# A change to a kernel

A Trainium2 kernel in Tile. Each change is traced through the code before it is run; then its result is given, and at the end why.

## The inputs

The reference program's inputs, by name, type and shape:

~~~text
x: float32 [1, 2048, 256]
ctx_1024: float32 [1, 1601, 256]
mask_Bx1xSxS2_bf0: bool [1, 1, 2048, 1601]
g_xattn: float32 [2]
g_ffn: float32 [2]
L0_xattn_wq_w: float32 [256, 256]
L0_xattn_wq_b: float32 [256]
L0_xattn_wk_w: float32 [256, 256]
L0_xattn_wk_b: float32 [256]
L0_xattn_wv_w: float32 [256, 256]
L0_xattn_wv_b: float32 [256]
L0_xattn_wo_w: float32 [256, 256]
L0_xattn_wo_b: float32 [256]
L0_xattn_ln_g: float32 [256]
L0_xattn_ln_b: float32 [256]
L0_ffn_w_gate: int32 [768, 256]
L0_ffn_w_up: int32 [768, 256]
L0_ffn_w_down: int32 [256, 768]
L1_xattn_Wq: float32 [256, 256]
L1_xattn_bq: float32 [256]
L1_xattn_Wk: float32 [256, 256]
L1_xattn_bk: float32 [256]
L1_xattn_Wv: float32 [256, 256]
L1_xattn_bv: float32 [256]
L1_xattn_Wo: float32 [256, 256]
L1_xattn_bo: float32 [256]
L1_ffn_gate_w: float32 [64, 256]
L1_ffn_gate_bias: float32 [64]
L1_ffn_Wg: float32 [64, 176, 256]
L1_ffn_Wu: float32 [64, 176, 256]
L1_ffn_Wd: float32 [64, 256, 176]
L1_ffn_Sg: float32 [352, 256]
L1_ffn_Su: float32 [352, 256]
L1_ffn_Sd: float32 [256, 352]
~~~

## The kernel

This version passes the check below. Parts that the changes do not touch are left out, as marked.

~~~python
from contextlib import ExitStack
import concourse.bass as bass
import concourse.tile as tile
from concourse import mybir
from concourse._compat import with_exitstack
F32 = mybir.dt.float32
I32 = mybir.dt.int32
U32 = mybir.dt.uint32
U8 = mybir.dt.uint8
AF = mybir.ActivationFunctionType
ALU = mybir.AluOpType
AX = mybir.AxisListType
PSUM = bass.MemoryType.PSUM
DRAM = bass.MemoryType.DRAM
P = 128
T = 2048
NK = 1601
D = 256
H = 16
HD = 16
TB = 512
NTB = T // TB
# ... lines 23 to 28 stand in the diff
E = 64
NG = 8
TOPG = 4
I = 176
SI = 2 * I
# ... lines 34 to 37 left out
SCH = [(0, P), (P, P), (2 * P, SI - 2 * P)]
# ... lines 39 to 44 left out
def bc(ap, axis, n):
    x = ap.unsqueeze(axis)
    shape = list(x.shape)
    shape[axis] = n
    return x.to_broadcast(shape)
@with_exitstack
def flamingo_kernel(ctx: ExitStack, tc: tile.TileContext, a: dict, out: bass.AP):
    nc = tc.nc
    cp = ctx.enter_context(tc.tile_pool(name="cp", bufs=1, side="left"))
    small = ctx.enter_context(tc.tile_pool(name="small", bufs=4, side="left"))
    dram = ctx.enter_context(tc.tile_pool(name="dram", bufs=1, space=DRAM))
    consts = cp.tile([P, C_ALL], F32, name="consts")
    rows = cp.tile([P, R_ALL], F32, name="rows")
    cols = cp.tile([P, 10], F32, name="cols")
    xres = cp.tile([P, T // P, D], F32, name="xres")
    pen = cp.tile([P, T // P], F32, name="pen")
    th = cp.tile([P, 4], F32, name="th")
    wgate = cp.tile([P, 2, E], F32, name="wgate")
    swg = cp.tile([P, 2, SI], F32, name="swg")
    swu = cp.tile([P, 2, SI], F32, name="swu")
    swd = cp.tile([P, len(SCH), D], F32, name="swd")
    ids = cp.tile([P, NJ, P], I32, name="ids")
    rws = cp.tile([P, NJ, P], F32, name="rws")
    tes = cp.tile([1, P], I32, name="tes")
    count = cp.tile([1, 1], I32, name="count")
    nc.sync.dma_start(consts, a["consts"])
    nc.sync.dma_start(cols, a["cols"])
    nc.scalar.dma_start(rows, a["rows"].partition_broadcast(P))
    ident = consts[:, C_ID : C_ID + P]
# ... lines 74 to 80 stand in the diff
    def blk(tb):
        return slice(4 * tb, 4 * tb + 4)
    def toks(tb):
        return slice(tb * TB, (tb + 1) * TB)
    def layernorm_pieces(src, dst, table=False):
        g = src.shape[1]
# ... lines 87 to 90 left out
        def spread(i0):
            for i in range(i0, i0 + 2):
                nc.vector.bn_stats(st[:, i, :], src[:, i, :])
                nc.vector.bn_aggr(mv[:, i, :], st[:, i, :])
        def apply():
# ... lines 96 to 99 left out
            if table:
                nc.scalar.activation(t, v, AF.Sqrt)
                nc.vector.reciprocal(y, t)
                steps = 1
            else:
                nc.vector.tensor_scalar(t.bitcast(I32), v.bitcast(I32), 1, None, ALU.logical_shift_right)
                nc.vector.tensor_scalar(y.bitcast(I32), t.bitcast(I32), -1.0, float(0x5F3759DF), ALU.mult, ALU.add)
                steps = 3
            nc.vector.tensor_scalar(v, v, -0.5, None, ALU.mult)
            for i in range(steps):
                nc.vector.tensor_mul(t, y, y)
                nc.vector.tensor_mul(t, t, v)
                nc.vector.scalar_tensor_tensor(rstd if i == steps - 1 else y, t, 1.5, y, ALU.add, ALU.mult)
            if table:
                for i in range(g):
                    nc.vector.tensor_scalar(
                        dst[:, i, :], src[:, i, :], mv[:, i, 0:1], rstd[:, i : i + 1], ALU.subtract, ALU.mult
                    )
            else:
                nc.vector.scalar_tensor_tensor(shift, mv[:, :, 0], -1.0, rstd, ALU.mult, ALU.mult)
        def write(i0):
            for i in range(i0, i0 + 2):
                nc.scalar.activation(
# ... lines 123 to 132 stand in the diff
        g = src.shape[1]
        for i in range(g):
            nc.tensor.transpose(ps[:, i * P : (i + 1) * P], src[:, i, k * P : (k + 1) * P], ident)
        if k == 0 and not both:
            nc.vector.tensor_copy(dst[:, k, :], ps[:, : g * P])
        else:
            nc.scalar.copy(dst[:, k, :], ps[:, : g * P])
    def transpose_block(src, dst, psum):
        for k in range(2):
            transpose_half(src, dst, psum, k)
    xtab = dram.tile([T + P, D], F32, name="xtab")
    lists = dram.tile([(E + 1) * T, 2], F32, name="lists")
    sums = [dram.tile([T + P, D], F32, name=f"sums{j}") for j in range(2)]
    ebase = cp.tile([P, E], F32, name="ebase")
# ... lines 147 to 157 left out
    def init_lists(init):
# ... lines 159 to 168 left out
        )
        nc.scalar.dma_start(xtab[T:, :], nothing)
        nc.scalar.dma_start(sums[0][T:, :], nothing)
        nc.scalar.dma_start(sums[1].rearrange("(n p) d -> p n d", p=P), bc(nothing, 1, T // P + 1))
    def route(n0, g, away, pool, psum, paced):
        def tile_(shape, name, dtype=F32):
            return pool.tile(
                [P, g, *shape], dtype, tag=name, name=name, bufs=2 if name in ("slot", "pair", "w8", "rec8") else 1
            )
        st = {}
        def choose():
            sc = st["sc"] = tile_([E], "sc")
            nc.vector.tensor_scalar_add(sc, away, 1.0)
            nc.vector.reciprocal(sc, sc)
            choice = st["choice"] = tile_([E], "choice")
            nc.vector.scalar_tensor_tensor(choice, sc, -1e30, bc(row(R_GB, E), 1, g), ALU.max, ALU.add)
# ... lines 185 to 187 left out
        def best(i):
            for f in range(NG):
                nc.vector.max(st["top"][:, i, f, :], st["choice"][:, i, f * 8 : (f + 1) * 8])
        def groups():
# ... lines 192 to 194 left out
            ahead = st["ahead"] = tile_([NG, NG], "ahead")
            tie = tile_([NG, NG], "tie")
            other, own = bc(gs, 2, NG), bc(gs, 3, NG)
# ... lines 198 to 201 left out
        def mask():
# ... lines 203 to 208 left out
        def eight():
            masked = st["masked"]
            rest = tile_([E], "rest")
# ... lines 212 to 219 left out
        def before():
# ... lines 221 to 228 left out
        def places():
            place = st["place"]
            nc.vector.tensor_mul(place, place, taken[:, slice(n0, n0 + g), :])
            at = st["at"] = tile_([8], "at")
            for i in range(g):
                nc.vector.max(at[:, i, :], place[:, i, :])
            slot = st["slot"] = tile_([8], "slot", I32)
            nc.vector.tensor_scalar(slot, at, -1.0, None, ALU.add)
            pair = st["pair"] = tile_([8, 2], "pair")
# ... lines 238 to 244 left out
        def same():
            eq = st["same"] = tile_([8, E], "same")
            nc.vector.tensor_tensor(eq, bc(st["place"], 2, 8), bc(st["at"], 3, E), ALU.is_equal)
        def own():
            nc.vector.tensor_mul(st["same"], st["same"], bc(st["w"], 2, 8))
        def sort():
            w8 = st["w8"] = tile_([8], "w8")
            nc.vector.reduce_sum(w8, st["same"], axis=AX.X)
        def weights():
# ... lines 254 to 256 left out
            rec = tile_([], "rec8")
# ... lines 258 to 260 left out
            if not paced:
                nc.vector.tensor_mul(st["pair"][:, :, :, 1], st["w8"], bc(rec, 2, 8))
        def put(i, ks):
            for k in ks:
                if paced:
                    nc.scalar.activation(
                        st["pair"][:, i, k, 1:2], st["w8"][:, i, k : k + 1], AF.Copy, scale=st["rec"][:, i : i + 1]
                    )
                ins = nc.gpsimd.indirect_dma_start(
                    out=lists,
                    out_offset=bass.IndirectOffsetOnAxis(ap=st["slot"][:, i, k : k + 1].bitcast(U32), axis=0),
                    in_=st["pair"][:, i, k, :],
                    in_offset=None,
                )
# ... lines 275 to 291 stand in the diff
        return main + [(1, lambda i=i: put(i, range(8))) for i in range(g)], []
# ... lines 293 to 303 stand in the diff
        ) as psA:
            wq0 = wA.tile([P, 2, D], F32, name="wq0")
            wo0 = wA.tile([P, 2, D], F32, name="wo0")
            kvm = wA.tile([P, 2, P], F32, name="kvm")
# ... lines 308 to 310 left out
            def psum():
                return psA.tile([P, TB], F32, tag="ps", name="ps")
            with tc.tile_pool(name="kv", bufs=1, side="left") as kv, tc.tile_pool(
                name="psKV", bufs=1, space=PSUM
            ) as psKV:
                cT = kv.tile([P, 2, NK], F32, name="cT")
                wkv0 = kv.tile([P, 2, 2 * D], F32, name="wkv0")
                wk1 = kv.tile([P, 2, NQ * P], F32, name="wk1")
# ... lines 319 to 324 left out
                nc.sync.dma_start(wk1, a["wk1"].rearrange("(k p) o -> p k o", p=P))
                for tb in range(NTB):
                    nc.sync.dma_start(
                        xres[:, blk(tb), :], a["x"][toks(tb), :].rearrange("(n p) d -> p n d", p=P)
# ... lines 329 to 341 stand in the diff
                    nc.gpsimd.dma_start(
                        mk[:, :, :NK], a["mask"][toks(tb), :].rearrange("(n p) s -> p n s", p=P)
                    )
                    anym = small.tile([P, 4], F32, tag="anym")
                    nc.vector.tensor_reduce(anym, mk.bitcast(I32), axis=AX.X, op=ALU.max)
                    nc.vector.tensor_scalar(anym, anym, 0.0, SENTINEL, ALU.not_equal, ALU.mult)
                    nc.vector.tensor_scalar(pen[:, blk(tb)], anym, 1e10, None, ALU.mult)
                ktv = [psKV.tile([P, P], F32, name=f"ktv{h}") for h in range(2)]
                def ktv_step(t):
                    ks = KT[t][1]
                    for h in range(2):
                        nc.tensor.matmul(
                            ktv[h],
                            kv0[:ks, t, h * P : (h + 1) * P],
# ... lines 356 to 379 left out
                for h in range(2):
                    nc.vector.scalar_tensor_tensor(kvm[:, h, :], ktv[h], 0.25, blkmask, ALU.mult, ALU.mult)
                for q in range(NQ):
                    for k0, ks in KCH:
                        ps = psum()
                        for k in range(2):
                            nc.tensor.matmul(
                                ps[:, :ks],
                                wk1[:, k, q * P : (q + 1) * P],
                                cT[:, k, k0 : k0 + ks],
                                start=(k == 0),
                                stop=(k == 1),
                            )
# ... lines 393 to 398 stand in the diff
                    nc.vector.tensor_scalar(w, wi, 1.0 / 127.0, None, ALU.mult)
            with tc.tile_pool(name="bA", bufs=2, side="left") as bA:
                init_lists(bA)
                xn0 = [None] * NTB
                xnT0 = [None] * NTB
                def project(tb):
                    qT = bA.tile([P, 2, TB], F32, tag="qT", name="qT")
                    cxT = bA.tile([P, 2, TB], F32, tag="cxT", name="cxT")
                    for h in range(2):
                        ps = psum()
                        for k in range(2):
                            nc.tensor.matmul(
                                ps,
                                wq0[:, k, h * P : (h + 1) * P],
                                xnT0[tb][:, k, :],
                                start=(k == 0),
                                stop=(k == 1),
                            )
                        nc.scalar.activation(qT[:, h, :], ps, AF.Identity, bias=bq0[:, h : h + 1])
                    for h in range(2):
                        ps = psum()
                        nc.tensor.matmul(ps, kvm[:, h, :], qT[:, h, :], start=True, stop=True)
                        nc.scalar.copy(cxT[:, h, :], ps)
                    return cxT
# ... lines 423 to 446 left out
                def norm2(tb):
                    xn = bA.tile([P, 4, D], F32, tag="yA", name="xn2")
                    layernorm(xres[:, blk(tb), :], xn)
                    xnT = bA.tile([P, 2, TB], F32, tag="xnT", name="xnT2", bufs=3)
                    transpose_block(xn, xnT, psum)
                    return xnT
                def gate_up(xnT):
                    hT = []
                    for c in range(NHC):
                        pg, pu = psum(), psum()
# ... lines 457 to 467 left out
                def down(tb, hT):
                    for i in range(4):
                        ps = psum()
                        for c in range(NHC):
                            nc.tensor.matmul(
                                ps[:, :D],
                                hT[c][:, i * P : (i + 1) * P],
                                wd[:, c, :],
                                start=(c == 0),
                                stop=(c == NHC - 1),
                            )
                        n = 4 * tb + i
                        nc.vector.scalar_tensor_tensor(
                            xres[:, n, :], ps[:, :D], th[:, 1:2], xres[:, n, :], ALU.mult, ALU.add
                        )
# ... lines 483 to 485 left out
                    xnT0[tb] = bA.tile([P, 2, TB], F32, tag="xnT", name="xnT0", bufs=3)
# ... lines 487 to 491 left out
                for tb in range(NTB):
                    nxt = norm2(tb + 1) if tb + 1 < NTB else None
                    down(tb, gate_up(xnT2))
                    xnT2 = nxt
        cp2 = ctx.enter_context(tc.tile_pool(name="cp2", bufs=1, side="left"))
        xnT4 = cp2.tile([P, 2, T], F32, name="xnT4")
        with tc.tile_pool(name="bB", bufs=2, side="left") as bB, tc.tile_pool(
            name="psS", bufs=3, space=PSUM
        ) as psS, tc.tile_pool(name="psM", bufs=2, space=PSUM) as psM, tc.tile_pool(
            name="psV", bufs=1, space=PSUM
        ) as psV, tc.manual_schedule(engines={nc.tensor.engine, nc.vector.engine, nc.scalar.engine, nc.sync.engine}):
            def psm():
                return psS.tile([P, TB], F32, tag="pss", name="psm")
            def pair():
                return psM.tile([P, 2, TB], F32, tag="psm2", name="psm2")
# ... lines 507 to 530 stand in the diff
                    return t[:, q, :], lambda x: x
                return (
                    t[:, 2 * (q % 2) : 2 * (q % 2) + 2, part_of(u, 0)[1]],
                    lambda x: x.rearrange("p (h n) -> p h n", h=2),
                )
            class Max:
                def __init__(self, u, qT):
                    self.u, self.qT = u, qT
# ... lines 539 to 548 stand in the diff
                        KTa[r, q, k0 : k0 + ks],
                        start=True,
                        stop=True,
                    )
                def half(self, j0):
                    group = self.groups[0]
# ... lines 555 to 577 stand in the diff
                def alone(self):
                    for j0 in (0, 2):
                        job, reduce = self.half(j0)
                        job(j0)
                        job(j0 + 1)
                        reduce()
                def finish(self):
                    qm = bB.tile([P, TB], F32, tag="qm", name="qm")
                    def reduce():
                        nc.vector.reduce_max(
                            self.pad.rearrange("p i (j r) -> p i j r", r=32)[:, :, :, HD], self.part, axis=AX.X
                        )
                    def turn():
                        ps = psm()
                        for i in range(4):
# ... lines 593 to 599 stand in the diff
                    ps = psm()
                    for i in range(4):
                        nc.tensor.matmul(
                            ps[:, 4 * i : 4 * i + 4], av[:, i * P : (i + 1) * P], sel[:, 0:P:32], start=True, stop=True
                        )
                    nc.vector.reciprocal(rec, ps[:, :16].rearrange("p (i j) -> p i j", j=4))
                wide = bB.tile([P, 4, 4, 32], F32, tag="wide", name="wide", bufs=1)
                def widen():
                    nc.scalar.copy(wide, bc(rec, 3, 32))
                def scale():
                    ps = psm()
                    for i in range(4):
# ... lines 612 to 638 stand in the diff
                these = slice(n0 * P, (n0 + g) * P)
                def gate():
                    ps = psm()
                    for i in range(g):
                        n = n0 + i
                        for k in range(2):
                            nc.tensor.matmul(
                                ps[:, i * E : (i + 1) * E],
                                xnT4[:, k, n * P : (n + 1) * P],
                                wgate[:, k, :],
                                start=(k == 0),
                                stop=(k == 1),
                            )
                    nc.scalar.activation(
# ... lines 653 to 661 stand in the diff
                    (3, gate),
                ]
# ... lines 664 to 689 stand in the diff
                        )
                    def add():
                        nc.vector.scalar_tensor_tensor(
                            o[0][:, i, :], ps[:, :D], th[:, 3:4], xres[:, 4 * tb + i, :], ALU.mult, ALU.add
                        )
# ... lines 695 to 705 stand in the diff
                    cnt = bB.tile([P, E], F32, name="cnt", bufs=1)
                    nc.vector.tensor_sub(cnt, carry, ebase)
                    ps = psm()
                    nc.tensor.matmul(ps[:E, :P], cnt, ones, start=True, stop=True)
                    nt = st["nt"] = bB.tile([E, P], F32, name="nt", bufs=1)
                    nc.vector.tensor_scalar(nt, ps[:E, :P], 0.0, None, ALU.is_gt)
                    for j in range(1, T // S):
                        nc.vector.scalar_tensor_tensor(nt, ps[:E, :P], float(j * S * P), nt, ALU.is_gt, ALU.add)
                def experts():
                    notafter = bB.tile([E, E], F32, name="notafter", bufs=1)
                    nc.vector.tensor_add(notafter, earlier[:E, :E], ident[:E, :E])
                    ps = psm()
                    nc.tensor.matmul(ps[:, :E], st["nt"], notafter, start=True, stop=True)
                    upto = bB.tile([P, E], F32, name="upto", bufs=1)
                    nc.vector.tensor_copy(upto, ps[:, :E])
                    nc.vector.tensor_copy(count, upto[0:1, E - 1 : E])
                    done = bB.tile([P, E], F32, name="done", bufs=1)
                    nc.vector.tensor_scalar(done, upto, pidx, None, ALU.is_le)
                    te = st["te"] = bB.tile([P, 1], F32, name="te", bufs=1)
                    nc.vector.reduce_sum(te, done, axis=AX.X)
                    nc.vector.tensor_mul(done, done, upto)
                    first = bB.tile([P, 1], F32, name="first", bufs=1)
                    nc.vector.reduce_max(first, done, axis=AX.X)
                    at = bB.tile([P, 1], F32, name="at1", bufs=1)
                    nc.vector.tensor_sub(at, pidx, first)
                    nc.vector.scalar_tensor_tensor(at, te, float(T // S), at, ALU.mult, ALU.add)
                    ati = lists_at["ati"] = bB.tile([P, 1], I32, name="ati", bufs=1)
                    nc.vector.tensor_scalar(ati, at, float(E * T // S), None, ALU.min)
                    nc.vector.tensor_scalar(te, te, float(E - 1), None, ALU.min)
                def turn():
                    ps = psm()
                    nc.tensor.transpose(ps[:1, :P], st["te"], ident)
                    nc.vector.tensor_copy(tes, ps[:1, :P])
                return [(1, numbers), (1, experts), (1, turn)]
            lists_at = {}
            def read_lists():
# ... lines 742 to 749 left out
                def turn(j, c, dst):
                    ps = psm()
                    nc.tensor.transpose(ps[:, :P], gotv[:, j, :, c], ident)
                    nc.vector.tensor_copy(dst[:, j, :], ps[:, :P])
                return [
                    lambda j=j, c=c, dst=dst: turn(j, c, dst) for c, dst in ((0, ids), (1, rws)) for j in range(NJ)
                ]
# ... lines 757 to 773 stand in the diff
                ahead.alone()
            atTs = {}
            class Chain:
                def __init__(self):
                    self.pieces, self.since = [], -99
                def add(self, pieces):
# ... lines 780 to 805 stand in the diff
            def weighted(u, t, es, half):
                ks = KT[t][1]
                if t == 0 and half == 0:
                    pvs[u] = psV.tile([P, TB], F32, tag="pv", name="pv")
                cs = slice(half * TB // 2, (half + 1) * TB // 2)
                for j in range(4):
                    nc.tensor.matmul(
                        pvs[u][32 * j : 32 * j + 32, cs],
                        Va[:ks, t, 4 * part_of(u, half)[0] + j, :],
                        es[j][:ks, cs],
                        start=(t == 0 and half == 0),
                        stop=(t == NKT - 1 and half == 1),
                    )
# ... lines 819 to 825 stand in the diff
                    if tb < NTB - 1 and q == NQ - 1:
                        give(tb, range(4), True)
                    elif tb == NTB - 1 and q % 2 == 1:
                        give(tb, range(q - 1, q + 1), q < NQ - 1)
            def give(tb, tiles, paced):
                n0 = 4 * tb + tiles[0]
                away, rest = norm4(n0, len(tiles))
                rest = finish_block(tb, atTs[tb], tiles) + rest
                for i in range(0, len(tiles), 2):
                    main, later = route(n0 + i, 2, away[:, i : i + 2, :], bB, psm, paced)
                    rest += main + ([(1, lambda x=later: puts.add(x))] if later else [])
                norms.add([(0, lambda: giving.add(rest))])
# ... lines 838 to 847 stand in the diff
                tb, q = divmod(u, NQ)
                for t in range(NKT):
                    if t == 6 and q == 1 and tb + 1 < NTB:
                        asking.add(block_queries(tb + 1))
                    if ahead is not None and not ahead.groups:
                        qms[u + 1], last = ahead.finish()
                        maxima.add(last)
                        ahead = None
# ... lines 856 to 889 stand in the diff
                for _ in range(between.get(n, 0)):
                    step()
            assert not puts.pieces
            while steps or late is not None:
                step()
            for piece in read_lists():
                piece()
    wE = ctx.enter_context(tc.tile_pool(name="wE", bufs=6, side="right"))
    bE = ctx.enter_context(tc.tile_pool(name="bE", bufs=3, side="left"))
# ... lines 899 to 902 left out
    tiles = {}
# ... lines 904 to 911 left out
        for name, c0, i0, n in (("Wg", 0, 0, I), ("Wu", I, IA, I - IA), ("Wu", 2 * I - IA, 0, IA)):
# ... lines 913 to 930 left out
    def turn(t, xg):
        ps = fixed("pxt", t, 2, lambda n: psX.tile([P, 2, S], F32, tag="px", name=n))
# ... lines 933 to 938 left out
    def up(t, xT, wgu):
        pab = fixed("pab", t, 2, lambda n: psAB.tile([P, 2, S], F32, tag="pab", name=n))
        pc = fixed("pc", t, 2, lambda n: psC.tile([P, S], F32, tag="pc", name=n))
        for dst, c0, n in ((pab[:IA, 0, :], 0, IA), (pc, IA, P), (pab[:IA, 1, :], 2 * I - IA, IA)):
            for k in range(2):
                nc.tensor.matmul(dst, wgu[:, k, c0 : c0 + n], xT[:, k, :], start=(k == 0), stop=(k == 1))
        h = fixed("hE", t, 3, lambda n: bE.tile([P, 2, S], F32, name=n, bufs=1))
        s = fixed("sE", t, 3, lambda n: bE.tile([P, 2, S], F32, name=n, bufs=1))
        IC = I - IA
        nc.scalar.activation(s[:IA, 0, :], pab[:IA, 0, :], AF.Silu)
        nc.scalar.activation(s[:IC, 1, :], pc[:IC], AF.Silu)
        nc.vector.tensor_mul(h[:IA, 0, :], s[:IA, 0, :], pab[:IA, 1, :])
        nc.vector.tensor_mul(h[:IC, 1, :], s[:IC, 1, :], pc[IC:])
        return h
    def down(t, h, wd):
        py = fixed("py", t, 2, lambda n: psY.tile([P, NJ, D], F32, tag="py", name=n))
        for j in range(NJ):
            for c, n in enumerate((IA, I - IA)):
                nc.tensor.matmul(
                    py[:, j, :], h[:n, c, j * P : (j + 1) * P], wd[:n, c, :], start=(c == 0), stop=(c == 1)
                )
        y = fixed("yE", t, 3, lambda n: bE.tile([P, NJ, D], F32, name=n, bufs=1))
        for j in range(NJ):
            nc.vector.tensor_scalar(y[:, j, :], py[:, j, :], rws[:, j, t : t + 1], None, ALU.mult)
            nc.gpsimd.indirect_dma_start(
                out=sums[j],
                out_offset=bass.IndirectOffsetOnAxis(ap=ids[:, j, t : t + 1].bitcast(U32), axis=0),
                in_=y[:, j, :],
                in_offset=None,
                compute_op=ALU.add,
            )
    n = nc.values_load(count, min_val=0, max_val=NT)
    with tc.manual_schedule(), ExitStack() as ifs:
        ws, xgs, xTs, hs = {}, {}, {}, {}
# ... lines 973 to 984 left out
    parts = [bE.tile([P, 2, 4, D], F32, tag="oF", name="oF", bufs=NTB) for _ in range(NTB)]
    with tc.manual_schedule(engines={nc.vector.engine, nc.scalar.engine, nc.sync.engine}):
        for tb in range(NTB):
# ... lines 988 to 991 left out
        for tb in range(NTB):
# ... lines 993 to 996 left out
def _layouts(x):
# ... lines 998 to 1033 left out
    cols = np.concatenate(
# ... lines 1035 to 1041 left out
    wo1 = np.zeros((H, 32, D), f)
# ... lines 1043 to 1086 left out
~~~

## The check

Each version is built for the chip and then run in the instruction-level simulator with its race detector on. The run must end, and the outputs must be finite and agree with the reference within bounds. A version can fail by a data race, a semaphore race, a deadlock, NaN or inf, wrong values, a read of memory that it has not written, or a refusal by the build. The simulator fills memory that was never written with NaN and refuses most reads of bytes that still belong to an earlier tile. Tile gives a tile its slot at its first write; tiles of one tag take their slots in the order in which the code first writes them, while other ready work may be reordered; a deadlock over slots is found when the kernel is built.

## Change 1, to the kernel above

~~~diff
--- before.py
+++ after.py
@@ -23,6 +23,7 @@
 NQ = 4
 KT = [(i * P, min(P, NK - i * P)) for i in range((NK + P - 1) // P)]
 NKT = len(KT)
+TAIL = NK - 3 * TB
 KCH = [(0, 512), (512, 512), (1024, 512), (1536, NK - 1536)]
 HID = 768
 NHC = HID // P
@@ -74,7 +75,8 @@
     blkmask = consts[:, C_BLK : C_BLK + P]
     sel = consts[:, C_SEL : C_SEL + P]
     tri = consts[:, C_TRI : C_TRI + NG * NG].rearrange("p (g f) -> p g f", f=NG)
-    bq0, bqp, bkp = cols[:, 0:2], cols[:, 2:6], cols[:, 6:10]
+    bq0, bkp = cols[:, 0:2], cols[:, 6:10]
+    bq1 = cp.tile([P, 2], F32, name="bq1")
     nc.scalar.activation(th, rows[:, R_G : R_G + 4], AF.Tanh)
     def row(start, n=D):
         return rows[:, start : start + n]
@@ -123,10 +125,10 @@
                     dst[:, i, :], src[:, i, :], AF.Identity, bias=shift[:, i : i + 1], scale=rstd[:, i : i + 1]
                 )
         pairs = range(0, g, 2)
-        pieces = [*[(1, lambda i=i: spread(i)) for i in pairs], (1, apply)]
+        pieces = [*[(1, lambda i=i: spread(i), 1.2) for i in pairs], (1, apply, 1.9)]
         return pieces if table else [*pieces, *[(1 if i else 2, lambda i=i: write(i)) for i in pairs]]
     def layernorm(src, dst):
-        for _, piece in layernorm_pieces(src, dst, True):
+        for _, piece, *_ in layernorm_pieces(src, dst, True):
             piece()
     def transpose_half(src, dst, psum, k, both=False):
         ps = psum()
@@ -275,17 +277,17 @@
                 tc.declare_no_dep(ins.ins, group="put", reason="slots are distinct")
                 tc.add_to_no_dep_group("put", ins.ins)
         main = [
-            (2, choose),
-            *[(1, lambda i=i: best(i)) for i in range(g)],
-            (1, groups),
-            (1, mask),
-            (1, eight),
-            (2, before),
-            (1, places),
-            (1, same),
-            (2, own),
-            (2, sort),
-            (2, weights),
+            (2, choose, 1.6),
+            *[(1, lambda i=i: best(i), 0.7) for i in range(g)],
+            (1, groups, 1.4),
+            (1, mask, 1.0),
+            (1, eight, 1.6),
+            (2, before, 0.9),
+            (1, places, 0.5),
+            (1, same, 1.2),
+            (2, own, 1.2),
+            (2, sort, 1.2),
+            (2, weights, 0.6),
         ]
         if paced:
             return main, [(2, lambda i=i, k=k: put(i, [k])) for i in range(g) for k in range(8)]
@@ -293,11 +295,12 @@
     with tc.tile_pool(name="att", bufs=1, side="right") as att:
         KTa = att.tile([P, NQ, NK], F32, name="KTa")
         Va = att.tile([P, NKT, H, 32], F32, name="Va")
-        wq1 = att.tile([P, 2, NQ * P], F32, name="wq1")
-        wo1 = att.tile([P, NQ, D], F32, name="wo1")
+        wq1 = att.tile([P, 2, D], F32, name="wq1")
+        wo1 = att.tile([P, 2, D], F32, name="wo1")
+        KTt = att.tile([P, NQ, 2 * TAIL], F32, name="KTt")
         maxpad = [att.tile([P, 4, P], F32, name=f"maxpad{i}") for i in range(2)]
         nc.gpsimd.memset(Va, 1.0)
-        for m in maxpad:
+        for m in [*maxpad, KTt]:
             nc.gpsimd.memset(m, 0.0)
         with tc.tile_pool(name="wA", bufs=1, side="left") as wA, tc.tile_pool(
             name="psA", bufs=6, space=PSUM
@@ -329,13 +332,23 @@
                     )
                 nc.sync.dma_start(wq0, a["wq0"].rearrange("(k p) o -> p k o", p=P))
                 nc.sync.dma_start(wo0, a["wo0"].rearrange("(k p) o -> p k o", p=P))
-                nc.sync.dma_start(wq1, a["wq1"].rearrange("(k p) o -> p k o", p=P))
-                nc.sync.dma_start(wo1, a["wo1"].rearrange("(q p) o -> p q o", p=P))
                 nc.sync.dma_start(wgate, a["wgate"].rearrange("(k p) o -> p k o", p=P))
                 nc.sync.dma_start(swg, a["Sg"].rearrange("(k p) i -> p k i", p=P))
                 nc.sync.dma_start(swu, a["Su"].rearrange("(k p) i -> p k i", p=P))
                 for c, (i0, n) in enumerate(SCH):
                     nc.sync.dma_start(swd[:n, c, :], a["Sd"][i0 : i0 + n, :])
+                for k in range(2):
+                    nc.sync.dma_start(
+                        wq1[:, k, :].rearrange("p (h r) -> p h r", r=HD),
+                        a["wq1"][k * P : (k + 1) * P, :].rearrange("p (h r) -> p h r", r=32)[:, :, :HD],
+                    )
+                for n in range(P // HD):
+                    nc.sync.dma_start(
+                        bq1[n * HD : (n + 1) * HD, :], a["cols"][n % 4 * 32 : n % 4 * 32 + HD, 2 + n // 4 : 6 : 2]
+                    )
+                for h in range(H):
+                    k, n = divmod(h, P // HD)
+                    nc.sync.dma_start(wo1[n * HD : (n + 1) * HD, k, :], a["wo1"][32 * h : 32 * h + HD, :])
                 for tb in range(NTB):
                     mk = kv.tile([P, 4, 1604], U8, tag="mk", name="mk", bufs=1)
                     nc.gpsimd.memset(mk[:, :, NK:1604], 0)
@@ -393,6 +406,9 @@
                         nc.scalar.activation(
                             KTa[:, q, k0 : k0 + ks], ps[:, :ks], AF.Identity, bias=bkp[:, q : q + 1]
                         )
+                for j in range(4):
+                    r = slice(32 * j, 32 * j + 32)
+                    nc.scalar.copy(KTt[r, :, j % 2 * TAIL : (j % 2 + 1) * TAIL], KTa[r, :, 3 * TB :])
                 for name, w, n in (("wg", wg, HID), ("wu", wu, HID), ("wd", wd, D)):
                     wi = kv.tile(list(w.shape), I32, tag="wi", name="wi", bufs=1)
                     nc.scalar.dma_start(wi, a[name].rearrange("(k p) o -> p k o", p=P))
@@ -507,24 +523,32 @@
             def queries(tb, qT):
                 xn = bB.tile([P, 4, D], F32, tag="xnB", name="xnB")
                 xnT = bB.tile([P, 2, TB], F32, tag="xnTB", name="xnTB", bufs=1)
-                def project(q):
+                qc = bB.tile([P, 2, TB], F32, tag="qc", name="qc", bufs=1)
+                def project(c):
                     ps = psm()
                     for k in range(2):
                         nc.tensor.matmul(
-                            ps, wq1[:, k, q * P : (q + 1) * P], xnT[:, k, :], start=(k == 0), stop=(k == 1)
-                        )
-                    nc.scalar.activation(qT[:, q, :], ps, AF.Identity, bias=bqp[:, q : q + 1])
+                            ps, wq1[:, k, c * P : (c + 1) * P], xnT[:, k, :], start=(k == 0), stop=(k == 1)
+                        )
+                    nc.scalar.activation(qc[:, c, :], ps, AF.Identity, bias=bq1[:, c : c + 1])
+                    for n in range(P // HD):
+                        q, j = divmod(c * P // HD + n, 4)
+                        nc.sync.dma_start(qT[32 * j : 32 * j + HD, q, :], qc[n * HD : (n + 1) * HD, c, :])
                 return [
                     *layernorm_pieces(xres[:, blk(tb), :], xn),
                     (2, lambda: transpose_half(xn, xnT, psm, 0, True)),
                     (2, lambda: transpose_half(xn, xnT, psm, 1, True)),
-                    *[(3 if q == 0 else 2, lambda q=q: project(q)) for q in range(NQ)],
+                    *[(3 if c == 0 else 2, lambda c=c: project(c)) for c in range(2)],
                 ]
             def part_of(u, half):
                 tb, q = divmod(u, NQ)
                 if tb < NTB - 1:
                     return q, slice(half * TB // 2, (half + 1) * TB // 2)
                 return 2 * (q % 2) + half, slice(q // 2 * TB // 2, (q // 2 + 1) * TB // 2)
+            def parts(u):
+                if u // NQ < NTB - 1:
+                    return [(u % NQ, slice(0, TB), slice(0, TB))]
+                return [(*part_of(u, h), slice(h * TB // 2, (h + 1) * TB // 2)) for h in range(2)]
             def of_unit(u, t):
                 tb, q = divmod(u, NQ)
                 if tb < NTB - 1:
@@ -539,10 +563,12 @@
                     self.pad = maxpad[u % 2]
                     self.part = bB.tile([P, 4, 4, 4], F32, tag="part", name="part")
                     self.groups = [(i, c) for i in range(4) for c in range(3)] + [None]
+                def at(self, i):
+                    q, cs = part_of(self.u, i // 2)
+                    return q, cs.start + i % 2 * P
                 def mm(self, out, i, j, k0, ks):
                     r = slice(32 * j, 32 * j + 32)
-                    q, cs = part_of(self.u, i // 2)
-                    n0 = cs.start + i % 2 * P
+                    q, n0 = self.at(i)
                     nc.tensor.matmul(
                         out,
                         self.qT[r, q, n0 : n0 + P],
@@ -555,23 +581,30 @@
                     if j0 == 2:
                         self.groups.pop(0)
                     ps = pair()
-                    n = NK - 3 * TB
                     heads = slice(j0, j0 + 2)
                     def job(j):
                         if group is not None:
                             i, c = group
                             self.mm(ps[:, j - j0, :], i, j, c * TB, TB)
-                        else:
-                            for i in range(4):
-                                self.mm(ps[:, j - j0, i * n : (i + 1) * n], i, j, 3 * TB, n)
+                            return
+                        r = slice(32 * j0, 32 * j0 + 64)
+                        for i in range(2):
+                            q, n0 = self.at(2 * (j - j0) + i)
+                            nc.tensor.matmul(
+                                ps[:, j - j0, i * 2 * TAIL : (i + 1) * 2 * TAIL],
+                                self.qT[r, q, n0 : n0 + P],
+                                KTt[r, q, :],
+                                start=True,
+                                stop=True,
+                            )
                     def reduce():
                         if group is not None:
                             i, c = group
                             nc.vector.reduce_max(self.part[:, i, heads, c], ps, axis=AX.X)
                         else:
                             nc.vector.reduce_max(
-                                self.part[:, :, heads, 3].rearrange("p i j -> p j i"),
-                                ps[:, :, : 4 * n].rearrange("p j (i k) -> p j i k", k=n),
+                                self.part[:, :, heads, 3].rearrange("p (b i) j -> p b i j", b=2),
+                                ps[:, :, : 4 * TAIL].rearrange("p b (i j k) -> p b i j k", i=2, j=2),
                                 axis=AX.X,
                             )
                     return job, reduce
@@ -593,7 +626,7 @@
                             nc.tensor.transpose(ps[:, i * P : (i + 1) * P], self.pad[:, i, :], ident)
                         mine, like = of_unit(self.u, self.qT)
                         nc.vector.tensor_add(like(qm), mine, like(ps))
-                    return qm, [(1, reduce), (2, turn)]
+                    return qm, [(1, reduce, 0.2), (2, turn, 0.7)]
             def normalise(u, av, atT):
                 rec = bB.tile([P, 4, 4], F32, tag="rec", name="rec")
                 def sums():
@@ -612,27 +645,28 @@
                         nc.tensor.transpose(
                             ps[:, i * P : (i + 1) * P], wide[:, i].rearrange("p j r -> p (j r)"), ident
                         )
-                    mine, like = of_unit(u, atT)
-                    nc.vector.tensor_mul(mine, like(av), like(ps))
-                return [(2, sums), (2, widen), (2, scale)]
+                    nc.vector.tensor_mul(av, av, ps)
+                    for q, of_block, mine in parts(u):
+                        for j in range(4):
+                            c, n = divmod(4 * q + j, P // HD)
+                            nc.sync.dma_start(
+                                atT[n * HD : (n + 1) * HD, c, of_block], av[32 * j : 32 * j + HD, mine]
+                            )
+                return [(2, sums, 0.3), (2, widen), (2, scale, 0.7)]
             def finish_block(tb, atT, tiles):
                 n0 = 4 * tb + tiles[0]
                 t = bB.tile([P, len(tiles), D], F32, tag="xnB", name="tB")
                 def project(i):
                     ps = psm()
-                    for q in range(NQ):
+                    for k in range(2):
                         nc.tensor.matmul(
-                            ps[:, :D],
-                            atT[:, q, i * P : (i + 1) * P],
-                            wo1[:, q, :],
-                            start=(q == 0),
-                            stop=(q == NQ - 1),
+                            ps[:, :D], atT[:, k, i * P : (i + 1) * P], wo1[:, k, :], start=(k == 0), stop=(k == 1)
                         )
                     nc.vector.tensor_add(t[:, i - tiles[0], :], ps[:, :D], row(R_BO1))
                     if i == tiles[-1]:
                         mine = xres[:, n0 : n0 + len(tiles), :]
                         nc.vector.scalar_tensor_tensor(mine, t, th[:, 2:3], mine, ALU.mult, ALU.add)
-                return [(3 if i == tiles[0] else 2, lambda i=i: project(i)) for i in tiles]
+                return [(3 if i == tiles[0] else 2, lambda i=i: project(i), 0.4) for i in tiles]
             def norm4(n0, g):
                 xn = bB.tile([P, g, D], F32, tag="xnB", name="xn4")
                 away = bB.tile([P, g, E], F32, tag="away", name="away", bufs=1)
@@ -653,9 +687,9 @@
                         away, ps[:, : g * E].rearrange("p (i e) -> p i e", e=E), AF.Exp, scale=-1.0
                     )
                     nc.sync.dma_start(xtab[these, :].rearrange("(n p) d -> p n d", p=P), xn)
-                (_, first), *rest = layernorm_pieces(xres[:, n0 : n0 + g, :], xn)
+                (_, *first), *rest = layernorm_pieces(xres[:, n0 : n0 + g, :], xn)
                 return away, [
-                    (2, first),
+                    (2, *first),
                     *rest,
                     (2, lambda: transpose_half(xn, xnT4[:, :, these], psm, 0, True)),
                     (2, lambda: transpose_half(xn, xnT4[:, :, these], psm, 1, True)),
@@ -664,26 +698,26 @@
             def shared(tb, hs):
                 o = []
                 def up(c, i0, n):
-                    ps = pair()
-                    for j, w in enumerate((swg, swu)):
+                    pg, pu = psm(), psm()
+                    for w, ps in ((swg, pg), (swu, pu)):
                         for k in range(2):
                             nc.tensor.matmul(
-                                ps[:n, j, :], w[:, k, i0 : i0 + n], xnT4[:, k, toks(tb)], start=(k == 0), stop=(k == 1)
+                                ps[:n], w[:, k, i0 : i0 + n], xnT4[:, k, toks(tb)], start=(k == 0), stop=(k == 1)
                             )
-                    h = hs[:n, c, :]
-                    nc.scalar.activation(h, ps[:n, 0, :], AF.Tanh, scale=0.5)
+                    h = hs[c][:n]
+                    nc.scalar.activation(h, pg[:n], AF.Tanh, scale=0.5)
                     def product():
-                        nc.vector.scalar_tensor_tensor(h, h, 1.0, ps[:n, 0, :], ALU.add, ALU.mult)
-                        nc.vector.scalar_tensor_tensor(h, h, 0.5, ps[:n, 1, :], ALU.mult, ALU.mult)
+                        nc.vector.scalar_tensor_tensor(h, h, 1.0, pg[:n], ALU.add, ALU.mult)
+                        nc.vector.scalar_tensor_tensor(h, h, 0.5, pu[:n], ALU.mult, ALU.mult)
                     return product
                 def down(i):
                     if i == 0:
                         o.append(bB.tile([P, 4, D], F32, tag="xnB", name="oS"))
-                    ps = pair()[:, 0, :]
+                    ps = psm()
                     for c, (i0, n) in enumerate(SCH):
                         nc.tensor.matmul(
                             ps[:, :D],
-                            hs[:n, c, i * P : (i + 1) * P],
+                            hs[c][:n, i * P : (i + 1) * P],
                             swd[:n, c, :],
                             start=(c == 0),
                             stop=(c == len(SCH) - 1),
@@ -695,11 +729,10 @@
                         if i == 3:
                             nc.sync.dma_start(sums[0][toks(tb), :].rearrange("(n p) d -> p n d", p=P), o[0])
                     return add
-                return [
-                    *[lambda c=c, i0=i0, n=n: up(c, i0, n) for c, (i0, n) in enumerate(SCH)],
-                    lambda: None,
-                    *[lambda i=i: down(i) for i in range(4)],
-                ]
+                return (
+                    [lambda c=c, i0=i0, n=n: up(c, i0, n) for c, (i0, n) in enumerate(SCH)],
+                    [lambda i=i: down(i) for i in range(4)],
+                )
             def tile_table():
                 st = {}
                 def numbers():
@@ -757,17 +790,20 @@
             NU = NTB * NQ
             LEAD = 2
             qTs = {}
+            qTw = [bB.tile([P, NQ, TB], F32, name=f"qTw{i}", bufs=1) for i in range(2)]
+            for w in qTw:
+                nc.gpsimd.memset(w, 0.0)
             def block_queries(tb):
-                qTs[tb] = bB.tile([P, NQ, TB], F32, tag="qTB", name="qTB")
+                qTs[tb] = qTw[tb % 2]
                 return queries(tb, qTs[tb])
             qms = {}
-            for _, piece in block_queries(0):
+            for _, piece, *_ in block_queries(0):
                 piece()
             first = Max(0, qTs[0])
             while first.groups:
                 first.alone()
             qms[0], last = first.finish()
-            for _, piece in last:
+            for _, piece, *_ in last:
                 piece()
             ahead = Max(1, qTs[0])
             for _ in range(LEAD):
@@ -780,26 +816,35 @@
                     if not self.pieces:
                         self.since = slot
                     self.pieces += pieces
-                def pop(self):
-                    if not self.pieces or slot < self.since + self.pieces[0][0]:
+                def pop(self, most=99):
+                    nonlocal debt
+                    if not self.pieces or slot < self.since + min(most, self.pieces[0][0]):
+                        return False
+                    if debt > 1.5 and self is not maxima:
                         return False
                     self.since = slot
-                    self.pieces.pop(0)[1]()
+                    _, piece, *work = self.pieces.pop(0)
+                    piece()
+                    debt += sum(work)
                     return True
             slot = 0
+            debt = 0.0
             maxima, norms, asking, giving, puts = [Chain() for _ in range(5)]
             def small_stage(u):
-                nonlocal slot
-                slot += 1 if u < NU - 1 else 2
-                any(chain.pop() for chain in (maxima, norms, asking, giving))
-                puts.pop()
-            def score(u, t, j, es):
+                nonlocal slot, debt
+                for _ in range(1 if u < NU - 1 else 2):
+                    slot += 1
+                    debt = max(0.0, debt - (0.6 if u < NU - 1 else 1.2))
+                    any(chain.pop() for chain in (maxima, norms, asking, giving))
+                    puts.pop(2 if u < NU - 1 else 1)
+            def score(u, t, j, es, ps):
                 k0, ks = KT[t]
                 r = slice(32 * j, 32 * j + 32)
-                ps = psm()
-                (q0, _), (q1, _) = [part_of(u, half) for half in range(2)]
-                for q, cs in [(q0, slice(0, TB))] if q0 == q1 else [(q0, slice(0, TB // 2)), (q1, slice(TB // 2, TB))]:
+                for q, _, cs in parts(u):
                     nc.tensor.matmul(ps[:ks, cs], KTa[r, q, k0 : k0 + ks], qms[u][r, cs], start=True, stop=True)
+                return lambda: expo(t, j, es, ps)
+            def expo(t, j, es, ps):
+                ks = KT[t][1]
                 es[j] = bB.tile([P, TB], F32, tag="es", name="es", bufs=9)
                 nc.scalar.activation(es[j][:ks], ps[:ks], AF.Exp, scale=0.25)
             pvs = {}
@@ -819,7 +864,7 @@
                 if t == NKT - 1 and half == 1:
                     tb, q = divmod(u, NQ)
                     if q == 0:
-                        atTs[tb] = bB.tile([P, NQ, TB], F32, tag="atT", name="atT", bufs=1)
+                        atTs[tb] = bB.tile([P, 2, TB], F32, tag="atT", name="atT", bufs=1)
                     av = bB.tile([P, TB], F32, tag="av", name="av")
                     nc.scalar.copy(av, pvs.pop(u))
                     norms.add(normalise(u, av, atTs[tb]))
@@ -838,10 +883,9 @@
             late = None
             def step():
                 nonlocal late
-                rest = steps.pop(0)() if steps else None
                 if late is not None:
                     late()
-                late = rest
+                late = steps.pop(0)() if steps else None
             steps = []
             before = None
             for u in range(NU):
@@ -856,34 +900,53 @@
                         if u + 2 < NU:
                             assert not asking.pieces or (u + 2) % NQ
                             ahead = Max(u + 2, qTs[(u + 2) // NQ])
-                    if u == NU - 1 and t == 0:
-                        hs = bB.tile([P, NQ, TB], F32, tag="qTB", name="hS")
-                        steps += [step for b in range(NTB - 1) for step in shared(b, hs)]
                     es = {}
+                    if u == NU - 1:
+                        if t == 0:
+                            hS = qTw[NTB % 2]
+                            hT = bB.tile([P, 2, TB], F32, tag="xnTB", name="hT", bufs=1)
+                            hQ = bB.tile([P, TB], F32, tag="qm", name="hQ")
+                            hs = [[hS[:, 0, :], hS[:, 1, :], hS[:, 2, :]], [hT[:, 0, :], hT[:, 1, :], hQ]] * 2
+                            downs = []
+                            for b in range(NTB - 1):
+                                ups, last = shared(b, hs[b])
+                                for i, up in enumerate(ups):
+                                    steps += [up, *downs[i : i + 1 if i < 2 else 4]]
+                                downs = last
+                            steps += downs
+                        banks = [pair(), pair()]
+                        rest = [score(u, t, j, es, banks[i // 2][:, i % 2, :]) for i, j in enumerate((3, 2, 0, 1))]
+                        for piece in rest:
+                            piece()
+                        for half in range(2):
+                            weighted(*before, half)
+                            small_stage(u)
+                            step()
+                        before = (u, t, es)
+                        continue
                     for half, (sa, sb) in enumerate(((3, 2), (0, 1))):
-                        job = None
-                        if ahead is not None:
-                            job, reduce = ahead.half(2 * half)
-                        score(u, t, sa, es)
+                        job, reduce = ahead.half(2 * half) if ahead is not None else (None, None)
+                        score(u, t, sa, es, psm())()
                         if job is not None:
                             job(2 * half + 1)
                             job(2 * half)
                             reduce()
-                        score(u, t, sb, es)
+                        score(u, t, sb, es, psm())()
                         if before is not None:
                             weighted(*before, half)
                         small_stage(u)
-                        step()
                     before = (u, t, es)
                 assert not maxima.pieces
             for half in range(2):
                 weighted(*before, half)
             assert not asking.pieces
-            steps += shared(NTB - 1, hs)
+            assert not steps
+            ups, last = shared(NTB - 1, hs[NTB - 1])
+            steps += ups + last
             between = {20: 1, 24: 2, 25: 1, 26: 1}
             norms.pieces.pop()[1]()
             assert len(giving.pieces) == 22 and len(norms.pieces) == 3
-            for n, (_, piece) in enumerate(norms.pieces + giving.pieces + tile_table()):
+            for n, (_, piece, *_) in enumerate(norms.pieces + giving.pieces + tile_table()):
                 piece()
                 if puts.pieces:
                     puts.pieces.pop(0)[1]()
~~~

### Trace

1. The hunks in order.
 - `TAIL = NK - 3 * TB` = 65.
 - `bqp` goes and `bq1` [P,2] comes.
 - Layernorm, route, maxima, normalise and finish pieces gain a third tuple field.
 - `wq1` becomes [P,2,256] and `wo1` [P,2,256]; new `KTt` [P,4,130] has a gpsimd memset.
 - DMAs pack `wq1`, `bq1` and `wo1`; ScalarE copies fill `KTt`.
 - `queries` projects into `qc`, and DMAs spread it into `qT`. `parts(u)` is new.
 - `Max.half` does the tail with 64 contraction rows; its reduce view changes.
 - `normalise` scales `av` in place and DMAs it into the packed `atT` [P,2,TB].
 - `shared` uses two `psm` tiles and a list of hidden buffers.
 - Static `qTw` replaces tag `qTB`.
 - `Chain.pop` gains `debt`; `small_stage` loops twice in the last unit.
 - `score` takes its bank. The last unit has its own branch with `pair()` banks and `hS`, `hT`, `hQ`. `step` runs `late` first.

2. Packed weights. Head h of 16 sits at padded columns 32h to 32h+31. `wq1[:, k, :]` takes 256 values from sixteen groups of 32, `[:, :, :HD]`, so k gives input rows and the column is 16h+r. The `wo1` loop has `divmod(h, 8)`: head 9 goes to rows 16:32, k=1, from row 288. Both agree with `atT`'s `divmod(4 * q + j, 8)`.

3. Bias. Head 8c+n has padded column 2+2c+n//4. The slice `2 + n // 4 : 6 : 2` gives 2,4 for n<4 and 3,5 after, hence c=0,1. Rows `n % 4 * 32` match. The source's last dimension is strided; the Trainium skill's DMA page calls that one descriptor per element, which is slow and not refused there. Per DMA that is 32 elements.

4. Is every row of `qT` written? The DMAs fill rows 32j to 32j+15 only. Rows 16 to 31 come from `nc.gpsimd.memset(w, 0.0)` over all of `qTw`, before `block_queries(0)`. Row 16 must stay zero in the query, because `finish` adds the maximum there from `maxpad`. No later write reaches it until `hS`. Closed by the memset.

5. `qTw` reuse. Block 1 writes `qTw[1]`, block 2 `qTw[0]`, block 3 `qTw[1]`. `block_queries(2)` is asked at unit 5, t=6; `qTw[0]`'s last reader is unit 3's maximum, finished in unit 2. `hS = qTw[NTB % 2]` is `qTw[0]`, while the last block reads `qTw[1]`. No live query is overwritten, and Tile orders the tracked accesses.

6. `KTt`. The copy for j=1 writes rows 32:64, columns 65:130; the rest of those rows is zero. With j0=0, `r` is rows 0:64, so columns 0:65 are head 0 and 65:130 head 1. For j0=2, rows 64:128 give heads 2 and 3. Copies cover 32 partitions from multiples of 32. The zero blocks multiply finite queries, so no NaN.

7. Tail output: `i * 130` up to 260 columns in bank `j - j0`, inside 512. Two start matmuls share a bank on disjoint columns, and neither accumulates, so cleared bits do no harm. Both use the same row tile `r`, so the PSUM page's row-tile collision does not arise. Job b covers tiles 2b and 2b+1; `(b i) j` against `p b (i j k)` puts tile 2b+i, head j0+j correctly. Both jobs run before `reduce`.

8. `normalise`. `sums` reads `av` before `scale` overwrites it; VectorE's `tensor_mul(av, av, ps)` has one PSUM input. For the last block, unit 13 (q=1) gives `parts` (2, 0:256, 0:256) and (3, 0:256, 256:512), as `part_of` did. All 8×16 rows and both c are filled by the four units (two in the last block) before `finish_block` reads tiles. Rows 16:32 of each head are not copied, and no packed row expects them.

9. Does `atT` with `bufs=1` close a slot cycle? Block b+1's first write is `scale` of its q=0 unit, at least 26 slots into the block. Block b's four `finish_block` pieces head the giving list: about 6 slots for norms, then 3+2+2+2. They precede it unless the previous list is long overdue. A full list is 4+8+26 = 38 pieces, waits 9+14+36 = 59, work 1.6+4.3+25.2 = 31.1. With asking 4.3 and four units of 1.9, debt is about 43, or 72 slots at 0.6. The two together, with lost slots, come near 95 to 100 of 104. That is tight, but an overrun of several slots is still absorbed.

10. The assertion `len(giving.pieces) == 22`. The last give has 2 + 6 + 12 + 2 = 22 pieces, which agrees if all else is drained. Units 12 to 14 hold 78 slots, unit 15 holds 52. Block 2's list needs about 85 slots. The q=1 list has 2+6+13 = 21 pieces with 35 slots of waits and 16.5 of work, which at 1.2 per slot is 14 slots. Sum about 125 with norms, against 130, and the loss estimate is generous. `norms` then holds sums, widen and scale after the `pop`: 3. It closes narrowly. Asking: 9 pieces with 15 slots of waits, and 30 or more slots before `Max(u + 2)` is made.

11. Puts. Block 2 adds 32, the q=1 route 16. In unit 15 `puts.pop(1)` allows one per slot when debt is at most 1.5, and the drain pops one after each of 3+22+3 = 28 pieces. `slot` and `pair` tiles have two buffers; a route's puts finish well before the second route after it in the estimates of steps 9 and 10.

12. Steps. Blocks 0 to 2: 3, then 3+4, then 3+4, then 4 = 21 entries; unit 15 calls `step` 26 times, so `assert not steps` holds and `late` is flushed. Block 2's first `up` is entry 11, about t=5 of unit 15, after its norm4. Hidden buffers alternate: `up` of b writes one set while `down` of b-1 reads the other. Block 3 uses the `hT`, `hQ` set, last read by block 1's downs.

13. `hQ` takes tag `qm` with two buffers: `qms[15]` stays live, and unit 14's slot is released after its last score. `weighted` reads `es` and `Va`, not `qms`. `hT` takes `xnTB`, released after block 3's projection.

14. PSUM. psS 3 + psM 4 + psV 1 = 8 banks. Between `up` and `product`, `pg` and `pu` hold two of three `pss` slots while small pieces run. Could a piece wait for `pu`'s release, which is later in program order? Each printed piece takes one `psm` and evacuates it within itself, so the third slot frees again; slots come from a free pool. `late()` runs before the next `up`, so four are never held. The last unit's scores use two pairs, all four banks, evacuated before the next t; `Max` is gone, `ahead` being `None` since unit 14, t=11.

15. `es` has 9 buffers: the previous four plus four new are 8 before `weighted` frees any.

16. Space: `wq1` and `wo1` fall 4096 B, `KTt` adds 2080, `qc` adds 4096, `atT` falls 4096, `bq1` is small. Net shrinkage. Names: the later `parts = [...]` and `def up` rebind only after the closures have run; `nonlocal debt` finds `debt = 0.0`; starred unpacking accepts both tuple lengths.

17. Nothing found fails. The riskiest new access is the held `pg`/`pu` pair with three `pss` slots, closed by `late()` preceding the next step. Next is the pacing against the 22-piece assertion, where an error would be a build refusal. The forecast is that the version passes.

Verdict before the run: it passes the check (chance of passing: 77 in 100).

### Result

The version deadlocked.

~~~text
DeadlockException: Deadlock detected!
Tile pair_9499 (needed by I-9500, InstIota from kernel.py::240) is waiting for a slot of tag 'pair' (without tag= or offset=, a tile's tag is its name) of pool 'bB' (bufs=2); all of that tag's slots are held by pair_7436, pair_8923.
Tile slot_9497 (needed by I-9498, InstTensorScalarPtr from kernel.py::238) is waiting for a slot of tag 'slot' (without tag= or offset=, a tile's tag is its name) of pool 'bB' (bufs=2); all of that tag's slots are held by slot_7434, slot_8921.
If the tiles on a line above must be live at the same time, raise bufs= for their tag or give some of them another tag.
  line 1146, in kernel: with _tile.TileContext(nc) as tc:
~~~

## Why change 1 failed

Another version passed the same check. Against the failing version:

~~~diff
--- before.py
+++ after.py
@@ -175,7 +175,7 @@
     def route(n0, g, away, pool, psum, paced):
         def tile_(shape, name, dtype=F32):
             return pool.tile(
-                [P, g, *shape], dtype, tag=name, name=name, bufs=2 if name in ("slot", "pair", "w8", "rec8") else 1
+                [P, g, *shape], dtype, tag=name, name=name, bufs=3 if name in ("slot", "pair", "w8", "rec8") else 1
             )
         st = {}
         def choose():
~~~

The message says that `slot` and `pair`, two buffers each, are held by two earlier routes when a third makes its first write in `places`. The write of `slot` is on VectorE, whose order `tc.manual_schedule` holds; that of `pair` is the iota which the message names. The oldest route frees its tiles only through `put`, whose ScalarE copy and indirect DMA are written by `puts.pop`. If `places` of the third route is written before those puts, and ScalarE work written between them needs VectorE work behind `places`, the held order asks it to precede its own release.

The change makes this possible in `pop`: `if debt > 1.5 and self is not maxima: return False` also stops `puts`, although its pieces carry no work. `small_stage` pops the working chains first, so they spend the allowance. By hand (not run): debt 1.4, a piece of 1.2 gives 2.6, then 2.0, then 1.4, and the next such piece takes it again. At no point in that sequence does `puts` see 1.5 or less. The last unit also runs the chains twice per stage, bringing routes closer. Before the change, `puts` depended only on its own wait of 2 slots, with one call per stage.

Which routes hold the tiles is not named; with two buffers they are likely the two preceding ones. The repair `bufs=3` gives the third route its own tiles, so its write no longer needs the late puts. This cures the cycle for this order; the starvation of `puts` remains.

On a chip. The build stops while the instructions are being ordered, so no program exists and nothing reaches a chip.

The trace in hindsight. Step 11 went wrong: "a route's puts finish well before the second route after it in the estimates of steps 9 and 10". Those steps estimate the lists of working pieces and never time the puts. The step did note that a put needs debt of at most 1.5, but then treated that as usually met. The order inside `small_stage` shows otherwise: `any(chain.pop() ...)` comes first and adds work, then `puts.pop` tests the same debt.

The interval to count was from the piece that adds a route's 16 puts to `places` of the second route after it. From block 2's first route to the q=1 route that is 12 + 1 + 2 + 6 + 8 = 29 working-list pieces with about 24.9 of work. That work alone takes some 21 slots at 1.2 per slot and 42 at 0.6, and the waits of these pieces add up to 45 slots, so the interval is at least 45 slots. It does not by itself show the overrun: the puts also queue behind those of earlier routes, and how many openings the working pieces leave them was not counted. Step 17 then ranked `pg`/`pu` and the 22-piece assertion as the risks and left the `slot` and `pair` buffers out. The message reports neither of those.

To carry over. When a change puts a shared work budget on queues that write instructions in a held order, count for each queue that releases buffers whether its pieces still come before the first write that reuses the slot. Include the order in which the queues are polled.
